# A change to a kernel

A Trainium2 kernel in raw Bass. Each change is traced through the code before it is run; then its result is given, and at the end why.

## The inputs

From the reference program:

~~~python
kernel_name = 'mk_vit_tower_d1_tok_img1024_r4_c922ec'
~~~

The reference program's inputs, by name, type and shape:

~~~text
x: float32 [64, 3, 96, 96]
L0_tok_W: float32 [256, 768]
L0_tok_b: float32 [256]
L0_attn_w_qkv: float32 [256, 768]
L0_attn_w_out: float32 [256, 256]
L0_attn_b_out: float32 [256]
L0_ffn_rW1: float32 [128, 256]
L0_ffn_rb1: float32 [128]
L0_ffn_ln_g: float32 [128]
L0_ffn_ln_b: float32 [128]
L0_ffn_rW2: float32 [8, 128]
L0_ffn_rb2: float32 [8]
L0_ffn_qW: float32 [8, 256, 256]
L0_ffn_qb: float32 [8, 256]
L0_ffn_kW: float32 [8, 256, 256]
L0_ffn_kb: float32 [8, 256]
L0_ffn_vW: float32 [8, 256, 256]
L0_ffn_vb: float32 [8, 256]
L0_ffn_oW: float32 [8, 256, 256]
L0_ffn_ob: float32 [8, 256]
~~~

## The kernel

This version passes the check below. Parts that the changes do not touch are left out, as marked.

~~~python
from contextlib import ExitStack
import numpy as np
import concourse.bass as bass
from concourse import mybir
F32 = mybir.dt.float32
BF16 = mybir.dt.bfloat16
U32 = mybir.dt.uint32
ALU = mybir.AluOpType
ACT = mybir.ActivationFunctionType
AX = mybir.AxisListType.X
IMAGES, CHANNELS, SIDE, PATCH = 64, 3, 96, 16
GRID = SIDE // PATCH
T = GRID * GRID
D = 256
HEADS, HD = 16, 16
NE = 8
RH = 128
P = 128
KC = D // P
BATCH = 16
NB = IMAGES // BATCH
PAIRS = BATCH // 2
HALF = PAIRS * T
TOK = BATCH * T
HG, HH = 4, 4
HT = HH * T
SLOT = 64
# ... lines 28 to 40 stand in the diff
def constants():
    t = np.zeros((P, CW), np.float32)
    row = np.arange(P)
    def put(name, a):
        lo, hi = CONSTS[name]
        t[:, lo:hi] = a
    put("ident", np.eye(P))
    put("negdiag", -(row[:, None] % SLOT == np.arange(T)[None]).astype(np.float32))
# ... lines 49 to 51 left out
    put("mean_d", 1.0 / D)
    put("mean_r", 1.0 / RH)
    put("same_image", valid[:, None] & valid[None] & (row[:, None] // SLOT == row[None] // SLOT))
    put("pick_image", row[:, None] == row[None] % 2)
    theta = (1.0 / np.float32(10000.0) ** (np.arange(0, HD, 2, dtype=np.float32) / np.float32(HD))).astype(np.float32)
    angle = np.outer(np.arange(T, dtype=np.float32), theta).astype(np.float32)
    angle = np.concatenate([angle, angle], axis=-1)[:, row % HD].T
    put("cos", np.cos(angle))
# ... lines 60 to 65 stand in the diff
    with ExitStack() as ctx:
        def sb(name, shape, dt=F32):
            return ctx.enter_context(nc.sbuf_tensor(name, shape, dt))
        gate_dram = nc.dram_tensor("gate_dram", (NE, NB, 2, HALF), F32).ap()
        ct = sb("ct", [P, CW])
        def const(name, rows=P):
            lo, hi = CONSTS[name]
            return ct[0:rows, lo:hi]
        same_image = sb("same_image", [P, P], BF16)
        tokb = sb("tokb", [P, KC])
# ... lines 76 to 80 left out
        rw1 = sb("rw1", [P, KC, RH])
        rw2 = sb("rw2", [RH, NE])
        rb2_row = sb("rb2_row", [1, NE])
        rvec = sb("rvec", [RH, 3])
        bias_all = sb("bias_all", [P, NE, 24])
        bias_cur = sb("bias_cur", [P, 24])
        bias_none = sb("bias_none", [P, 24])
        vbT = sb("vbT", [P, KC, NE])
        obias_col = sb("obias_col", [P, KC, NE])
        ob_nat = sb("ob_nat", [NE, D])
        obias = sb("obias", [NE, D])
# ... lines 92 to 99 stand in the diff
        QP = sb("QP", [P, 2, HG, PAIRS, P], BF16)
        Kb = sb("Kb", [P, HALF], BF16)
        VP = sb("VP", [P, PAIRS, HEADS, HD, 2])
        rowmax = sb("rowmax", [P, 4, HEADS])
        maxdiag = sb("maxdiag", [P, 4, HEADS, T], BF16)
        probs = sb("probs", [P, 2, HEADS, T])
        rsum = sb("rsum", [P, 2, HH, T])
        scale_o = sb("scale_o", [P, 2, HH, T])
        gate_rep = sb("gate_rep", [P, 2, PAIRS, T])
# ... lines 109 to 121 stand in the diff
        _at = [0]
        def small(*shape, dt=F32):
            n = int(np.prod(shape))
            a = KH_room[:, _at[0]:_at[0] + n]
            _at[0] += n
            a = a.bitcast(U32) if dt == U32 else a
            return a if len(shape) == 1 else a.rearrange("p (a b) -> p a b", a=shape[0]) if len(shape) == 2 else \
                a.rearrange("p (a b c) -> p a b c", a=shape[0], b=shape[1])
        lg, rs = small(4, NT, NE), small(4, NT)
        top, topi, topf = small(NT, 8), small(NT, 8, dt=U32), small(NT, 8)
        gsel, gates = small(2, NT, NE), small(NT, NE)
        bank = [ctx.enter_context(nc.psum_tensor(f"bank{i}", [P, 512], F32)) for i in range(8)]
# ... lines 134 to 145 stand in the diff
        half = lambda i: slice(i * HALF, (i + 1) * HALF)
        by_token = lambda a: a.rearrange("p (n t) -> p n t", t=T)
        def step(e, b):
            return S2 + e * NB + b
        @block.sync
        def _(sp):
            def load(dst, src, s):
                sp.dma_start(dst, src).then_inc(S[s], 16)
# ... lines 154 to 158 left out
            sp.wait_ge(S["x_loaded"], 16)
# ... lines 160 to 167 left out
            for b in range(2, NB):
                sp.wait_ge(S["x_loaded"], b * 16)
                sp.wait_ge(S["patch_done"], (b - 2) * 4 + 4)
                load(xpix[b % 2], pixels[b], "x_loaded")
            def regroup(s):
                sp.wait_ge(S["o_ready"], s * PAIRS + PAIRS)
# ... lines 174 to 186 left out
            for b in range(NB):
                regroup(b)
            load(wqk[:, 0], matrix(0, 0), "wqk_loaded")
            load(wqk[:, 1], matrix(0, 1), "wqk_loaded")
            load(wv[:], matrix(0, 2), "wv_loaded")
# ... lines 192 to 199 stand in the diff
                    s = step(e, b)
                    if isinstance(e, int) and e == 0 and b == 0:
                        load_gates(e, 1)
                    else:
                        regroup(s - 1)
                        if b < NB - 1:
                            load_gates(e, b + 1)
                        elif not last:
                            load_gates(e + 1, 0)
                    if b == 0 and not (isinstance(e, int) and e == 0):
                        sp.wait_ge(S["out_done"], s * 4)
                        load(wo[:], matrix(e, 3), "wo_loaded")
                    if b == NB - 2 and not last:
                        sp.wait_ge(S["q_done"], (s + 1) * HG + HG)
                        sp.wait_ge(S["k_done"], (s + 1) * HG + HG)
                        load(wqk[:, 0], matrix(e + 1, 0), "wqk_loaded")
                        load(wqk[:, 1], matrix(e + 1, 1), "wqk_loaded")
                    if b == NB - 1 and not last:
                        sp.wait_ge(S["v_done"], s * PAIRS + PAIRS)
# ... lines 219 to 224 left out
            for b in range(NB):
                sp.wait_ge(S["out_added"], step(NE - 1, b) * 4 + 4)
                load(out[b], h[:, b], "out_stored")
            sp.wait_ge(S["out_stored"], NB * 16)
        @block.tensor
        def _(pe):
            mm = nc.tensor.matmul
            ident = const("ident")
            def product(o, pairs):
# ... lines 234 to 266 stand in the diff
                    for e in range(NE):
                        last = product(bank[7][:, 400 + m * NE + e:401 + m * NE + e],
                                       [(oW_all[:, e, c, m * P:(m + 1) * P], vbT[:, c, e:e + 1]) for c in range(KC)])
                last.then_inc(S["obcol_mm"], 1)
                pe.wait_ge(S["obcol_copied"], 1)
                for m in range(KC):
                    last = nc.tensor.transpose(bank[7][0:NE, m * P:(m + 1) * P], obias_col[:, m, :], ident)
# ... lines 274 to 288 stand in the diff
                        pe.wait_ge(S["normed"], b * 4 + 4)
                        if b == 0:
                            pe.wait_ge(S["rope_w_loaded"], 6 * 16)
                    elif b == 0:
                        pe.wait_ge(S["wqk_loaded"], (s - S2) * (32 // NB) + 32)
                for t, (done, wait) in enumerate(zip(("q_done", "k_done"), waits)):
                    if wait:
                        pe.wait_ge(S[wait[0]], wait[1])
                    for w, o in ((wqk[:, t], proj[t]), (wrot[:, :, t * D:(t + 1) * D], maxb[t]))[:2 if rope else 1]:
                        for i in range(2):
                            last = product(o[i * 64:(i + 1) * 64, 0:HALF],
                                           [(w[:, c, g * 64:(g + 1) * 64], xn[:, b, c, half(i)]) for c in range(KC)])
                    last.then_inc(S[done], 1)
            def project_v(s, b, p, rope, wait):
                if wait:
                    pe.wait_ge(S[wait[0]], wait[1])
                if p == 0 and b == 0 and not rope:
                    pe.wait_ge(S["wv_loaded"], (s - S2) * (16 // NB) + 16)
                for i in range(2):
                    at = i * HALF + p * T
                    last = product(proj[p % 2][i * SLOT:i * SLOT + T, 0:D], [(xn[:, b, c, at:at + T], wv[:, c, :]) for c in range(KC)])
                last.then_inc(S["v_done"], 1)
            def project_out(s, b, j, wait, first):
                if j == 0:
                    pe.wait_ge(S["ot_loaded"], s * 64 + 64)
                    if b == 0 and not first:
                        pe.wait_ge(S["wo_loaded"], (s - S2) * (16 // NB) + 16)
# ... lines 316 to 320 left out
            def maxima(s, b, p):
                if p == 0:
                    pe.wait_ge(S["q_free"], s * HG + HG)
                    pe.wait_ge(S["k_prep"], s * HG + HG)
                    if isinstance(s, int) and s == 0:
                        pe.wait_ge(S["zeroed"], 6)
                for u in range(2):
                    if not (isinstance(s, int) and s == 0 and p == 0):
                        pe.wait_ge(S["max_ready"], s * 16 + 2 * p - 1 + u)
                    for k in range(2):
                        g = 2 * u + k
                        last = mm(maxb[u][:, k * HT:(k + 1) * HT], QP[:, b % 2, g, p, :], KH[:, b % 2, g, p, :], start=True, stop=True)
                    last.then_inc(S["max_mm"], 1)
            def scores(s, b, p):
                pe.wait_ge(S["maxdiag_ready"], s * PAIRS + p + 1)
                for u in range(2):
# ... lines 337 to 340 left out
                    for k in range(2):
                        g = 2 * u + k
                        last = mm(scb[u][:, k * HT:(k + 1) * HT], KP[:, b % 2, g, p, :], QH[:, b % 2, g, p, :], start=False, stop=k == 1)
                    last.then_inc(S["score_done"], 1)
            def values(s, p):
# ... lines 346 to 355 left out
                for g in range(HG):
                    last = mm(o[g * 32:(g + 1) * 32, HT:2 * HT], const("ones_pair"),
                              probs[:, p % 2, g * HH:(g + 1) * HH, :].rearrange("p h t -> p (h t)"), start=True, stop=True)
                last.then_inc(S["pv_done"], 1)
            def attend(s, b, follows, nxt, rope, out_prev, outs_before=False):
                n, nb = s + 1, nxt
                def outputs(j, *waits):
                    if nxt is None:
                        waits = (("v_free", s * PAIRS + 7), ("v_free", s * PAIRS + 8)) if j == 0 else \
                            (("out_added", (s - 1) * 4 + 1), ("out_added", (s - 1) * 4 + 2))
                    for k in range(2):
                        project_out(s - 1, (b - 1) % NB, j + k, waits[k], rope)
# ... lines 368 to 370 left out
                for p in range(PAIRS):
# ... lines 372 to 390 left out
                    if nxt is not None and p == 4:
                        project_v(n, nb, 0, rope, ("q_free", n * HG + HG))
                        project_v(n, nb, 1, rope, ("k_free", n * HG + HG))
                    if out_prev and p == 5:
                        outputs(0, ("v_free", n * PAIRS + 3), ("v_free", n * PAIRS + 4))
                    if nxt is not None and p == 6:
                        for q in (4, 5):
# ... lines 398 to 406 stand in the diff
                waits = (("out_added", (b - 2) * 4 + 3), ("out_added", (b - 2) * 4 + 4)) if b >= 2 else \
# ... lines 408 to 466 stand in the diff
                    nxt = (b + 1) % NB if not (last_one and b == NB - 1) else None
                    attend(s, b, not (first and b == 0), nxt, False, not (first and b == 0), not (first and b < 2))
            expert(0, True, False)
            with pe.Fori(1, NE - 1) as e:
                expert(e, False, False)
            expert(NE - 1, False, True)
            s = step(NE - 1, NB - 1)
            values(s, PAIRS - 1)
            for j in range(4):
                project_out(s, NB - 1, j, ("out_added", (s - 1) * 4 + 3 + j) if j < 2 else ("out_added", s * 4 + j - 1), False)
        @block.scalar
        def _(act):
# ... lines 479 to 509 stand in the diff
                if rope:
                    act.wait_ge(S["rope_q_ready"], b * HG + g + 1)
                else:
                    act.wait_ge(S["q_done"], s * HG + g + 1)
                for hh in range(HH):
                    act_f(QH[:, b % 2, g, :, hh * T:(hh + 1) * T], src, ACT.Identity,
                          bias=bias[:, g * HH + hh:g * HH + hh + 1], scale=hmask[:, hh:hh + 1])
                for i in range(2):
                    lo, hi = i * 64, (i + 1) * 64
                    last = act_f(QP[lo:hi, b % 2, g, :, i * SLOT:i * SLOT + T], src[lo:hi], ACT.Identity,
                                 bias=bias[lo:hi, 16 + g:17 + g], scale=1.0)
                last.then_inc(S["q_free"], 1)
            def copy_v(s, p):
                act.wait_ge(S["v_done"], s * PAIRS + p + 1)
                for i in range(2):
                    rows_ = slice(i * SLOT, i * SLOT + T)
                    last = act_f(VP[rows_, p, :, :, i], proj[p % 2][rows_, 0:D].rearrange("k (n d) -> k n d", d=HD), ACT.Copy)
                last.then_inc(S["v_free"], 1)
            def exps(s, p):
                for u in range(2):
# ... lines 530 to 532 left out
                    act_f(probs[:, p % 2, u * 8:(u + 1) * 8, :], scb[u][:, 0:2 * HT].rearrange("p (h t) -> p h t", t=T),
                          ACT.Exp, scale=HD ** -0.5).then_inc(S["exp_done"], 1)
            def attend(s, b, nxt):
                for p in range(PAIRS):
# ... lines 537 to 539 left out
                    if nxt is not None and p < HG:
                        if p == 0 and nxt == 0:
                            act.wait_ge(S["bias_ready"], (s + 1 - S2) // NB + 1 if isinstance(s, int) else bias_count[0])
                        prepare_q(s + 1, nxt, p, False)
                    if nxt is not None and p >= HG:
                        for q in range(2 * (p - HG), min(2 * (p - HG) + 2, PAIRS - 1)):
                            copy_v(s + 1, q)
            bias_count = [None]
            act.wait_ge(S["zeroed"], 6)
            for b in range(NB):
                for g in range(HG):
                    prepare_q(b, b, g, True)
# ... lines 552 to 578 stand in the diff
            for g in range(HG):
                prepare_q(S2, 0, g, False)
            for p in range(7):
                copy_v(S2, p)
            def expert(e, last_one):
# ... lines 584 to 591 left out
        def _(dve):
            v = nc.vector
            hmask = const("hmask")
            v.memset(bias_none[:], 0.0).then_inc(S["zeroed"], 1)
            dve.wait_ge(S["small_loaded"], NSMALL * 16)
            v.tensor_copy(same_image[:], const("same_image")).then_inc(S["cast_done"], 1)
            for g in range(HG):
# ... lines 599 to 630 stand in the diff
                for t, (done, dst, ready) in enumerate((("q_done", rope_q, "rope_q_ready"), ("k_done", rope_k, "rope_k_ready"))):
                    dve.wait_ge(S[done], s * HG + g + 1)
                    n = s * HG + g
                    if n:
                        dve.wait_ge(S[ready], n)
                    v.tensor_tensor(by_token(rope_a[:, t]), by_token(proj[t][:, 0:HALF]), cos, ALU.mult).then_inc(S["rope_part"], 1)
                    v.tensor_tensor(by_token(rope_b[:, t]), by_token(maxb[t][:, 0:HALF]), sin, ALU.mult).then_inc(S["rope_part"], 1)
                    dve.wait_ge(S["rope_part"], (n * 2 + t) * 2 + 2)
                    if t == 0 and n:
                        dve.wait_ge(S["q_free"], n)
                    if t == 1 and n:
                        dve.wait_ge(S["k_free"], n)
                    v.tensor_tensor(dst, rope_a[:, t], rope_b[:, t], ALU.add).then_inc(S[ready], 1)
                dve.wait_ge(S["rope_k_ready"], n + 1)
            def prepare_k(s, b, g, rope):
                src = by_token(rope_k if rope else proj[1][:, 0:HALF])
                bias = bias_none if rope else bias_cur
                if rope:
                    rope_sum(s, b, g)
                else:
                    dve.wait_ge(S["k_done"], s * HG + g + 1)
                for i in range(2):
                    lo, hi = i * 64, (i + 1) * 64
                    v.tensor_scalar(KP[lo:hi, b % 2, g, :, i * SLOT:i * SLOT + T], src[lo:hi], bias[lo:hi, 20 + g:21 + g], None, ALU.add)
                if not (isinstance(s, int) and s == 0 and g == 0):
                    dve.wait_ge(S["k_prep"], s * HG + g)
                v.tensor_scalar(by_token(Kb[:]), src, bias[:, 20 + g:21 + g], None, ALU.add).then_inc(S["k_free"], 1)
                dve.wait_ge(S["k_free"], s * HG + g + 1)
                for hh in range(HH):
                    last = v.tensor_scalar(KH[:, b % 2, g, :, hh * T:(hh + 1) * T], by_token(Kb[:]), hmask[:, hh:hh + 1], None, ALU.mult)
                last.then_inc(S["k_prep"], 1)
            def add_out(s, b, j, bias):
# ... lines 663 to 665 left out
                if bias is None:
                    last = v.tensor_tensor(hs, proj[j % 2][:, 0:HALF], hs, ALU.add)
                else:
                    last = v.scalar_tensor_tensor(out=hs, in0=proj[j % 2][:, 0:HALF], scalar=bias[:, m:m + 1], in1=hs,
                                                  op0=ALU.add, op1=ALU.add)
                last.then_inc(S["out_added"], 1)
# ... lines 672 to 678 left out
            def normalize(s, b, p, gated):
# ... lines 680 to 684 left out
                v.reciprocal(rsum[:, p % 2], o[:, HT:2 * HT].rearrange("p (h t) -> p h t", t=T)).then_inc(S["rsum_ready"], 1)
# ... lines 686 to 689 left out
                if gated:
                    if p == 0:
                        dve.wait_ge(S[f"gate_loaded{b % 2}"], (s - b - S2) * 16 + b // 2 * 32 + 32)
                    v.tensor_tensor(scale_o[:, p % 2], rsum[:, p % 2], gate_rep[:, b % 2, p:p + 1, :].to_broadcast([P, HH, T]),
                                    ALU.mult).then_inc(S["scale_ready"], 1)
                    dve.wait_ge(S["scale_ready"], n - S2 * PAIRS + 1)
                    factor = scale_o
                v.tensor_tensor(ON[:, :, p, :], o[:, 0:HT].rearrange("p (h t) -> p h t", t=T), factor[:, p % 2],
                                ALU.mult).then_inc(S["o_ready"], 1)
            def attend(s, b, follows, nxt, rope, out_prev):
# ... lines 700 to 705 left out
                for p in range(PAIRS):
# ... lines 707 to 716 left out
                    if nxt is not None and p < HG:
                        if p == 0 and nxt == 0:
                            dve.wait_ge(S["bias_ready"], bias_count[0])
# ... lines 720 to 723 left out
            dve.wait_ge(S["zeroed"], 6)
            for b in range(NB):
                for g in range(HG):
                    prepare_k(b, b, g, True)
                attend(b, b, False, None, True, b > 0)
# ... lines 729 to 751 stand in the diff
                ins.then_inc(S["gstep"], 1)
# ... lines 753 to 759 stand in the diff
            then(v.tensor_reduce(rs[:, 1], lg[:, 1], AX, ALU.add))
            then(v.reciprocal(rs[:, 2], rs[:, 1]))
            then(v.tensor_tensor(lg[:, 2], lg[:, 1], wide(rs[:, 2]), ALU.mult))
            for t in range(NT):
                last = v.max(top[:, t, :], lg[:, 2, t, :])
            then(last)
            for t in range(NT):
                last = v.max_index(topi[:, t, :], top[:, t, :], lg[:, 2, t, :])
            then(last)
            then(v.tensor_copy(topf[:], topi[:]))
            then(v.tensor_tensor(rs[:, 3], top[:, :, 0], top[:, :, 1], ALU.add))
            then(v.reciprocal(rs[:, 0], rs[:, 3]))
            iota = const("iota", RT).rearrange("p (t e) -> p t e", e=NE)
            for k in range(2):
                then(v.tensor_tensor(gsel[:, k], iota, wide(topf[:, :, k]), ALU.is_equal))
# ... lines 775 to 791 stand in the diff
                    nxt = (b + 1) % NB if not (last_one and b == NB - 1) else None
                    attend(step(e, b), b, not (first and b == 0), nxt, False, not (first and b == 0))
            expert(0, True, False)
            with dve.Fori(1, NE - 1) as e:
# ... lines 796 to 802 left out
        def _(pool):
# ... lines 804 to 810 left out
            pool.wait_ge(S["patch_done"], 4 * NB)
            g_.memset(KP[:, 1], 0.0).then_inc(S["zeroed"], 1)
            def diagonal(s, p):
# ... lines 814 to 816 left out
                g_.tensor_tensor(maxdiag[:, p % 4], rowmax[:, p % 4].unsqueeze(2).to_broadcast([P, HEADS, T]),
                                 const("negdiag").unsqueeze(1).to_broadcast([P, HEADS, T]), ALU.mult).then_inc(S["maxdiag_ready"], 1)
            def load_bias(e):
                src = bias_all[:, e] if isinstance(e, int) else bias_all[:, bass.ds(e, 1), :].rearrange("p o n -> p (o n)")
                g_.tensor_copy(bias_cur[:], src).then_inc(S["bias_ready"], 1)
# ... lines 822 to 826 left out
            def expert(e, last_one):
                for b in range(NB):
                    s = step(e, b)
                    for p in range(PAIRS):
                        diagonal(s, p)
                        if b == NB - 2 and p == 6 and not last_one:
                            pool.wait_ge(S["q_free"], (s + 1) * HG + HG)
                            pool.wait_ge(S["k_free"], (s + 1) * HG + HG)
# ... lines 835 to 871 left out
~~~

## The check

Each version is built for the chip and then run in the instruction-level simulator with its race detector on. The run must end, and the outputs must be finite and agree with the reference within bounds. A version can fail by a data race, a semaphore race, a deadlock, NaN or inf, wrong values, a read of memory that it has not written, or a refusal by the build. The simulator fills memory that was never written with NaN and refuses most reads of bytes that still belong to an earlier tile.

## Change 1, to the kernel above

~~~diff
--- before.py
+++ after.py
@@ -28,13 +28,15 @@
 PAD = SLOT - T
 S2 = NB
 FC = CHANNELS * PATCH * PATCH // P
+NU = NB * 2
+NQ = HALF // 4
 RT = 96
 NT = NB * TOK // RT
 EPS = 1e-5
 CONSTS = {}
 _at = 0
 for _n, _w in (("ident", P), ("negdiag", T), ("hmask", HH), ("ones_pair", 32), ("mean_d", P), ("mean_r", P),
-               ("same_image", P), ("pick_image", P), ("cos", T), ("sin", T), ("iota", NT * NE), ("ones", P), ("eps", 1)):
+               ("same_image", P), ("pick_image", P), ("cos", T), ("sin", T), ("iota", NT * NE), ("ones", P), ("eps", 1), ("spread", 4 * P)):
     CONSTS[_n] = (_at, _at + _w)
     _at += _w
 CW = _at
@@ -60,6 +62,7 @@
     put("sin", np.sin(angle) * np.where(row % HD < HD // 2, -1, 1)[:, None])
     put("iota", np.tile(np.arange(NE), NT)[None])
     put("ones", 1.0)
+    put("spread", np.repeat(row[:, None] == 32 * np.arange(4)[None], P, axis=1))
     put("eps", EPS)
     return t
 def build(nc, pixels, tokW, tokB, wqkv1, wrot1, wout1, bout1, rW1, rvecs, rW2, rb2, wts, qkb, vb, oW, ob, table, out):
@@ -92,8 +95,8 @@
         h = sb("h", [P, NB, KC, TOK])
         xn = sb("xn", [P, NB, KC, TOK])
         sq = sb("sq", [P, KC, TOK])
-        std = sb("std", [P, 2, HALF])
-        rstd = sb("rstd", [P, 2, HALF])
+        std = sb("std", [P, 4, NQ])
+        rstd = sb("rstd", [P, 4, NQ])
         QH = sb("QH", [P, 2, HG, PAIRS, HT])
         KP = sb("KP", [P, 2, HG, PAIRS, P])
         KH = sb("KH", [P, 2, HG, PAIRS, HT], BF16)
@@ -109,13 +112,13 @@
         ON = sb("ON", [P, HH, PAIRS, T])
         OT = sb("OT", [P, KC, TOK])
         rope_a, rope_b = sq[:, 0].rearrange("p (t n) -> p t n", t=2), sq[:, 1].rearrange("p (t n) -> p t n", t=2)
-        rope_q, rope_k = std[:, 0], std[:, 1]
+        rope_q, rope_k = (gate_rep[:, t].rearrange("p n t -> p (n t)") for t in range(2))
         def room(tile, t, n):
             return tile[:, t].rearrange("p g n t -> p (g n t)")[:, 0:n]
         xpix = [room(QH, t, FC * TOK).rearrange("p (c n) -> p c n", c=FC) for t in range(2)]
         oW_all = room(KP, 0, NE * KC * D).rearrange("p (e c n) -> p e c n", e=NE, c=KC)
         tokw = room(KP, 1, FC * D).rearrange("p (c n) -> p c n", c=FC)
-        gatesT = room(QH, 0, NB * TOK)[0:NE]
+        gatesT = [OT[0:NE].rearrange("p c n -> p (c n)"), sq[0:NE].rearrange("p c n -> p (c n)")]
         r = room(QH, 1, NB * TOK)
         rsq = room(QH, 1, 2 * NB * TOK)[:, NB * TOK:]
         KH_room = KH[0:RT, 1].rearrange("p g n t -> p (g n t)").bitcast(F32)
@@ -134,12 +137,12 @@
         proj, maxb, scb, valb = bank[0:2], bank[2:4], bank[4:6], bank[6:8]
         S = {n: ctx.enter_context(nc.semaphore(n)) for n in (
             "small_loaded oW_loaded rope_w_loaded cast_done zeroed bias_masked obcol_mm obcol_copied obias_tr obias_made "
-            "x_loaded patch_done h_ready mean_done centered squared var_done std_ready rstd_ready normed "
+            "x_loaded patch_done h_ready mean_done centered squared var_done std_ready rstd_ready rep_done normed "
             "bias_ready q_done q_free k_done k_free rope_part rope_q_ready rope_k_ready k_prep "
             "v_done v_free gate_loaded0 gate_loaded1 "
             "max_mm max_ready maxdiag_ready score_done exp_done pv_done rsum_ready scale_ready o_ready "
             "ot_loaded out_done out_added wqk_loaded wv_loaded wo_loaded "
-            "r_done r_ready rmean_done rcentered rsquared rvar_done rstd_done rrstd r_normed r_relu logit_done gstep gexp "
+            "r_done r_ready rmean_done rcentered rsquared rvar_done rstd_done rrstd rrep_done r_normed r_relu logit_done gstep gexp "
             "gates_ready gtr_done gtr_copied gate_stored gobias_done gobias_added out_stored").split()}
         block = ctx.enter_context(nc.Block())
         NSMALL = 10
@@ -192,8 +195,9 @@
             sp.wait_ge(S["out_done"], NB * 4)
             load(wo[:], matrix(0, 3), "wo_loaded")
             sp.wait_ge(S["gtr_copied"], NB * 2)
-            load(gate_dram.rearrange("e b i n -> e (b i n)"), gatesT, "gate_stored")
-            sp.wait_ge(S["gate_stored"], 16)
+            for k in range(2):
+                load(gate_dram[:, 2 * k:2 * k + 2].rearrange("e b i n -> e (b i n)"), gatesT[k], "gate_stored")
+            sp.wait_ge(S["gate_stored"], 32)
             load_gates(0, 0)
             def expert(e, last):
                 for b in range(NB):
@@ -234,33 +238,43 @@
                 for k, (lhsT, rhs) in enumerate(pairs):
                     last = mm(o, lhsT, rhs, start=(k == 0), stop=(k == len(pairs) - 1))
                 return last
-            def patches(b):
-                pe.wait_ge(S["x_loaded"], b * 16 + 16)
-                for j in range(4):
-                    i, m = j // 2, j % 2
+            def patches(b, i):
+                if i == 0:
+                    pe.wait_ge(S["x_loaded"], b * 16 + 16)
+                for m in range(2):
+                    j = i * 2 + m
                     if b:
                         pe.wait_ge(S["h_ready"], (b - 1) * 4 + j + 1)
                     product(bank[j][:, 0:HALF], [(tokw[:, c, m * P:(m + 1) * P], xpix[b % 2][:, c, half(i)]) for c in range(FC)])\
                         .then_inc(S["patch_done"], 1)
-            def means(n, b):
-                for i in range(2):
-                    u = n * 8 + b * 2 + i
-                    if n == 0:
-                        pe.wait_ge(S["h_ready"], b * 4 + i * 2 + 2)
-                    else:
-                        pe.wait_ge(S["out_added"], b * 4 + 4)
-                    if u >= 2:
-                        pe.wait_ge(S["centered"], (u - 1) * 2)
-                    product(bank[4 + i][:, 0:HALF], [(const("mean_d"), h[:, b, c, half(i)]) for c in range(KC)])\
-                        .then_inc(S["mean_done"], 1)
-            def variances(n, b):
-                for i in range(2):
-                    u = n * 8 + b * 2 + i
-                    pe.wait_ge(S["squared"], u + 1)
-                    if u >= 2:
-                        pe.wait_ge(S["std_ready"], u - 1)
-                    product(bank[6 + i][:, 0:HALF], [(const("mean_d"), sq[:, c, half(i)]) for c in range(KC)])\
-                        .then_inc(S["var_done"], 1)
+            def mean(n, u):
+                b, i, w = u // 2, u % 2, n * NU + u
+                if n == 0:
+                    pe.wait_ge(S["h_ready"], u * 2 + 2)
+                else:
+                    pe.wait_ge(S["out_added"], b * 4 + 4)
+                if w >= 2:
+                    pe.wait_ge(S["centered"], (w - 1) * 2)
+                product(bank[4 + i][:, 0:HALF], [(const("mean_d"), h[:, b, c, half(i)]) for c in range(KC)])\
+                    .then_inc(S["mean_done"], 1)
+            def variance_of(o, w, terms):
+                for k in range(4):
+                    last = product(o[k * 32:(k + 1) * 32, 0:NQ], [(w[:, 0:32], t[:, k * NQ:(k + 1) * NQ]) for t in terms])
+                return last
+            def spread(o, compact):
+                for k in range(4):
+                    last = mm(o[:, k * NQ:(k + 1) * NQ], const("spread")[:, k * P:(k + 1) * P], compact, start=True, stop=True)
+                return last
+            def variance(n, u):
+                i, w = u % 2, n * NU + u
+                pe.wait_ge(S["squared"], w + 1)
+                if w >= 2:
+                    pe.wait_ge(S["normed"], (w - 1) * 2)
+                variance_of(bank[6 + i], const("mean_d"), [sq[:, c, half(i)] for c in range(KC)]).then_inc(S["var_done"], 1)
+            def replicate(n, u):
+                i, w = u % 2, n * NU + u
+                pe.wait_ge(S["rstd_ready"], w + 1)
+                spread(bank[6 + i], rstd[:, i]).then_inc(S["rep_done"], 1)
             def output_bias():
                 pe.wait_ge(S["oW_loaded"], 16)
                 for m in range(KC):
@@ -274,15 +288,16 @@
                 last.then_inc(S["obias_tr"], 1)
                 pe.wait_ge(S["obias_made"], 1)
             pe.wait_ge(S["small_loaded"], NSMALL * 16)
-            patches(0)
+            for k in range(NU + 3):
+                if k < NU:
+                    patches(k // 2, k % 2)
+                if 0 <= k - 1 < NU:
+                    mean(0, k - 1)
+                if 0 <= k - 2 < NU:
+                    variance(0, k - 2)
+                if 0 <= k - 3 < NU:
+                    replicate(0, k - 3)
             output_bias()
-            for k in range(1, NB + 2):
-                if k < NB:
-                    patches(k)
-                if k <= NB:
-                    means(0, k - 1)
-                if k >= 2:
-                    variances(0, k - 2)
             def project_qk(s, b, g, rope, waits):
                 if g == 0:
                     if rope:
@@ -398,9 +413,9 @@
                             project_v(n, nb, q, rope, ("out_added", (s - 1) * 4 + q - 3) if out_prev else ("v_free", n * PAIRS + q - 1))
                     if nxt is not None and p == 7:
                         project_v(n, nb, 6, rope, ("out_added", (s - 1) * 4 + 3) if out_prev else ("v_free", n * PAIRS + 5))
-            def project_all(s, b, rope, waits):
-                for g in range(HG):
-                    project_qk(s, b, g, rope, waits if g == 0 else (("q_free", s * HG + g), ("k_free", s * HG + g)))
+            def project_rest(s, b, rope):
+                for g in range(1, HG):
+                    project_qk(s, b, g, rope, (("q_free", s * HG + g), ("k_free", s * HG + g)))
                 for p in range(7):
                     project_v(s, b, p, rope, (("q_free", "k_free")[p], s * HG + HG) if p < 2 else ("v_free", s * PAIRS + p - 1))
             for b in range(NB):
@@ -408,59 +423,65 @@
                     (("v_free", 7), ("v_free", 8)) if b else (None, None)
                 if b:
                     pe.wait_ge(S["max_ready"], b * 16)
-                project_all(b, b, True, waits)
+                project_qk(b, b, 0, True, waits)
+                project_rest(b, b, True)
                 attend(b, b, False, None, True, b > 0)
                 values(b, PAIRS - 1)
             s = NB - 1
             for j in range(4):
                 project_out(s, s, j, ("out_added", (s - 1) * 4 + 3 + j) if j < 2 else ("out_added", s * 4 + j - 1), True)
             pe.wait_ge(S["o_ready"], NB * PAIRS)
-            for k in range(NB + 1):
-                if k < NB:
-                    means(1, k)
-                if k:
-                    variances(1, k - 1)
-            for u in range(2 * NB):
-                b, i = u // 2, u % 2
-                pe.wait_ge(S["normed"], 16 + 4 * b + 4)
-                if u >= 2:
-                    pe.wait_ge(S["r_ready"], u - 1)
-                product(bank[i][:, 0:HALF], [(rw1[:, c, :], xn[:, b, c, half(i)]) for c in range(KC)]).then_inc(S["r_done"], 1)
-            for k in range(2 * NB + 2):
-                if k < 2 * NB:
-                    pe.wait_ge(S["r_ready"], k + 1)
-                    if k >= 2:
-                        pe.wait_ge(S["rcentered"], k - 1)
-                    mm(bank[2 + k % 2][:, 0:HALF], const("mean_r"), r[:, half(k)], start=True, stop=True).then_inc(S["rmean_done"], 1)
-                if k >= 2:
-                    u = k - 2
+            for k in range(NU + 7):
+                if k < NU:
+                    mean(1, k)
+                if 0 <= k - 1 < NU:
+                    variance(1, k - 1)
+                if 0 <= k - 2 < NU:
+                    replicate(1, k - 2)
+                if 0 <= k - 3 < NU:
+                    u = k - 3
+                    b, i = u // 2, u % 2
+                    pe.wait_ge(S["normed"], (NU + u + 1) * 2)
+                    if u >= 2:
+                        pe.wait_ge(S["rcentered"], u - 1)
+                    product(bank[i][:, 0:HALF], [(rw1[:, c, :], xn[:, b, c, half(i)]) for c in range(KC)]).then_inc(S["r_done"], 1)
+                if 0 <= k - 4 < NU:
+                    u = k - 4
+                    pe.wait_ge(S["r_ready"], u + 1)
+                    mm(bank[u % 2][:, 0:HALF], const("mean_r"), r[:, half(u)], start=True, stop=True).then_inc(S["rmean_done"], 1)
+                if 0 <= k - 5 < NU:
+                    u = k - 5
                     pe.wait_ge(S["rsquared"], u + 1)
                     if u >= 2:
-                        pe.wait_ge(S["rstd_done"], u - 1)
-                    mm(bank[4 + u % 2][:, 0:HALF], const("mean_r"), rsq[:, half(u)], start=True, stop=True).then_inc(S["rvar_done"], 1)
+                        pe.wait_ge(S["r_normed"], u - 1)
+                    variance_of(bank[2 + u % 2], const("mean_r"), [rsq[:, half(u)]]).then_inc(S["rvar_done"], 1)
+                if 0 <= k - 6 < NU:
+                    u = k - 6
+                    pe.wait_ge(S["rrstd"], u + 1)
+                    spread(bank[2 + u % 2], rstd[:, 2 + u % 2]).then_inc(S["rrep_done"], 1)
             for t in range(NT):
                 pe.wait_ge(S["r_relu"], t // 3 + 1)
-                o = bank[0][0:RT, t * NE:(t + 1) * NE]
+                o = bank[4][0:RT, t * NE:(t + 1) * NE]
                 mm(o, r[:, t * RT:(t + 1) * RT], rw2[:], start=True, stop=False)
                 last = mm(o, const("ones", 1)[:, 0:RT], rb2_row[:], start=False, stop=True)
             last.then_inc(S["logit_done"], 1)
+            project_qk(S2, 0, 0, False, (("rcentered", NU), None))
             pe.wait_ge(S["gates_ready"], 1)
-            for u in range(2 * NB):
-                if u >= 4:
-                    pe.wait_ge(S["gtr_copied"], u - 3)
+            for u in range(NU):
+                if u >= 2:
+                    pe.wait_ge(S["gtr_copied"], u - 1)
                 for t in range(3):
-                    last = nc.tensor.transpose(bank[u % 4][0:NE, t * RT:(t + 1) * RT], gates[:, u * 3 + t, :], ident[0:RT, 0:RT])
+                    last = nc.tensor.transpose(bank[2 + u % 2][0:NE, t * RT:(t + 1) * RT], gates[:, u * 3 + t, :], ident[0:RT, 0:RT])
                 last.then_inc(S["gtr_done"], 1)
+            project_rest(S2, 0, False)
             for n in range(4 * NB):
                 b, m, i = n // 4, n // 2 % 2, n % 2
                 pe.wait_ge(S["gtr_copied"], 2 * b + i + 1)
                 if n >= 4:
                     pe.wait_ge(S["gobias_added"], n - 3)
-                mm(bank[4 + n % 4][:, 0:HALF], obias[:, m * P:(m + 1) * P], gatesT[:, half(2 * b + i)],
+                mm(bank[4 + n % 4][:, 0:HALF], obias[:, m * P:(m + 1) * P], gatesT[b // 2][:, half(2 * (b % 2) + i)],
                    start=True, stop=True).then_inc(S["gobias_done"], 1)
             pe.wait_ge(S["gobias_added"], 4 * NB)
-            pe.wait_ge(S["gate_stored"], 16)
-            project_all(S2, 0, False, (("gtr_copied", 2 * NB), ("gtr_copied", 2 * NB)))
             def expert(e, first, last_one):
                 for b in range(NB):
                     s = step(e, b)
@@ -479,31 +500,29 @@
             act_f = nc.scalar.activation
             hmask = const("hmask")
             act.wait_ge(S["small_loaded"], NSMALL * 16)
-            def squares(n, b):
-                for i in range(2):
-                    u = n * 8 + b * 2 + i
-                    act.wait_ge(S["centered"], (u + 1) * 2)
-                    if u >= 2:
-                        act.wait_ge(S["var_done"], u - 1)
-                    act_f(sq[:, :, half(i)], xn[:, b, :, half(i)], ACT.Square).then_inc(S["squared"], 1)
-            def roots(n, b):
-                for i in range(2):
-                    u = n * 8 + b * 2 + i
-                    act.wait_ge(S["var_done"], u + 1)
-                    if u >= 2:
-                        act.wait_ge(S["rstd_ready"], u - 1)
-                    act_f(std[:, i], bank[6 + i][:, 0:HALF], ACT.Sqrt, bias=const("eps"), scale=1.0).then_inc(S["std_ready"], 1)
-            for k in range(NB + 2):
-                if k < NB:
-                    for j in range(4):
-                        i, m = j // 2, j % 2
-                        act.wait_ge(S["patch_done"], k * 4 + j + 1)
-                        act_f(h[:, k, m, half(i)], bank[j][:, 0:HALF], ACT.Identity, bias=tokb[:, m:m + 1], scale=1.0)\
+            def square(n, u):
+                b, i, w = u // 2, u % 2, n * NU + u
+                act.wait_ge(S["centered"], (w + 1) * 2)
+                if w >= 2:
+                    act.wait_ge(S["var_done"], w - 1)
+                act_f(sq[:, :, half(i)], xn[:, b, :, half(i)], ACT.Square).then_inc(S["squared"], 1)
+            def root(n, u):
+                i, w = u % 2, n * NU + u
+                act.wait_ge(S["var_done"], w + 1)
+                if w >= 2:
+                    act.wait_ge(S["rstd_ready"], w - 1)
+                act_f(std[:, i], bank[6 + i][:, 0:NQ], ACT.Sqrt, bias=const("eps"), scale=1.0).then_inc(S["std_ready"], 1)
+            for k in range(NU + 2):
+                if k < NU:
+                    b, i = k // 2, k % 2
+                    for m in range(2):
+                        act.wait_ge(S["patch_done"], k * 2 + m + 1)
+                        act_f(h[:, b, m, half(i)], bank[i * 2 + m][:, 0:HALF], ACT.Identity, bias=tokb[:, m:m + 1], scale=1.0)\
                             .then_inc(S["h_ready"], 1)
-                if 1 <= k <= NB:
-                    squares(0, k - 1)
-                if k >= 2:
-                    roots(0, k - 2)
+                if 0 <= k - 1 < NU:
+                    square(0, k - 1)
+                if 0 <= k - 2 < NU:
+                    root(0, k - 2)
             def prepare_q(s, b, g, rope):
                 src = by_token(rope_q if rope else proj[0][:, 0:HALF])
                 bias = bias_none if rope else bias_cur
@@ -552,27 +571,29 @@
                 for p in range(7):
                     copy_v(b, p)
                 attend(b, b, None)
-            for k in range(NB + 1):
-                if k < NB:
-                    squares(1, k)
-                if k:
-                    roots(1, k - 1)
-            for u in range(2 * NB):
-                act.wait_ge(S["r_done"], u + 1)
-                act_f(r[:, half(u)], bank[u % 2][:, 0:HALF], ACT.Identity, bias=rvec[:, 0:1], scale=1.0).then_inc(S["r_ready"], 1)
-            for k in range(2 * NB + 1):
-                if k < 2 * NB:
-                    act.wait_ge(S["rcentered"], k + 1)
-                    act_f(rsq[:, half(k)], r[:, half(k)], ACT.Square).then_inc(S["rsquared"], 1)
-                if k:
-                    u = k - 1
+            for k in range(NU + 7):
+                if k < NU:
+                    square(1, k)
+                if 0 <= k - 1 < NU:
+                    root(1, k - 1)
+                if 0 <= k - 3 < NU:
+                    u = k - 3
+                    act.wait_ge(S["r_done"], u + 1)
+                    act_f(r[:, half(u)], bank[u % 2][:, 0:HALF], ACT.Identity, bias=rvec[:, 0:1], scale=1.0).then_inc(S["r_ready"], 1)
+                if 0 <= k - 4 < NU:
+                    u = k - 4
+                    act.wait_ge(S["rcentered"], u + 1)
+                    act_f(rsq[:, half(u)], r[:, half(u)], ACT.Square).then_inc(S["rsquared"], 1)
+                if 0 <= k - 5 < NU:
+                    u = k - 5
                     act.wait_ge(S["rvar_done"], u + 1)
                     if u >= 2:
                         act.wait_ge(S["rrstd"], u - 1)
-                    act_f(std[:, u % 2], bank[4 + u % 2][:, 0:HALF], ACT.Sqrt, bias=const("eps"), scale=1.0).then_inc(S["rstd_done"], 1)
-            for u in range(2 * NB):
-                act.wait_ge(S["r_normed"], u + 1)
-                act_f(r[:, half(u)], r[:, half(u)], ACT.Relu, bias=rvec[:, 2:3], scale=rvec[:, 1:2]).then_inc(S["r_relu"], 1)
+                    act_f(std[:, 2 + u % 2], bank[2 + u % 2][:, 0:NQ], ACT.Sqrt, bias=const("eps"), scale=1.0).then_inc(S["rstd_done"], 1)
+                if 0 <= k - 6 < NU:
+                    u = k - 6
+                    act.wait_ge(S["r_normed"], u + 1)
+                    act_f(r[:, half(u)], r[:, half(u)], ACT.Relu, bias=rvec[:, 2:3], scale=rvec[:, 1:2]).then_inc(S["r_relu"], 1)
             act.wait_ge(S["gstep"], 2)
             act_f(lg[:, 1], lg[:, 0], ACT.Exp).then_inc(S["gexp"], 1)
             act.wait_ge(S["bias_ready"], 1)
@@ -599,32 +620,35 @@
                 for hh in range(HH):
                     last = v.tensor_scalar(bias_all[:, :, g * HH + hh], bias_all[:, :, 16 + g], hmask[:, hh:hh + 1], None, ALU.mult)
             last.then_inc(S["bias_masked"], 1)
+            def center(n, u):
+                b, i, w = u // 2, u % 2, n * NU + u
+                dve.wait_ge(S["mean_done"], w + 1)
+                for c in range(KC):
+                    v.tensor_tensor(xn[:, b, c, half(i)], h[:, b, c, half(i)], bank[4 + i][:, 0:HALF],
+                                    ALU.subtract).then_inc(S["centered"], 1)
+            def invert(n, u):
+                i, w = u % 2, n * NU + u
+                dve.wait_ge(S["std_ready"], w + 1)
+                if w >= 2:
+                    dve.wait_ge(S["rep_done"], w - 1)
+                v.reciprocal(rstd[:, i], std[:, i]).then_inc(S["rstd_ready"], 1)
+            def scale(n, u):
+                b, i, w = u // 2, u % 2, n * NU + u
+                dve.wait_ge(S["rep_done"], w + 1)
+                for c in range(KC):
+                    xs = xn[:, b, c, half(i)]
+                    v.tensor_tensor(xs, xs, bank[6 + i][:, 0:HALF], ALU.mult).then_inc(S["normed"], 1)
+            for k in range(1, NU + 3):
+                if 0 <= k - 1 < NU:
+                    center(0, k - 1)
+                if 0 <= k - 2 < NU:
+                    invert(0, k - 2)
+                if 0 <= k - 3 < NU:
+                    scale(0, k - 3)
             dve.wait_ge(S["obcol_mm"], 1)
             v.tensor_copy(obias_col[:].rearrange("p m e -> p (m e)"), bank[7][:, 400:400 + KC * NE]).then_inc(S["obcol_copied"], 1)
             dve.wait_ge(S["obias_tr"], 1)
             v.tensor_tensor(obias[:], bank[7][0:NE, 0:D], ob_nat[:], ALU.add).then_inc(S["obias_made"], 1)
-            def center(n, b):
-                for i in range(2):
-                    dve.wait_ge(S["mean_done"], n * 8 + b * 2 + i + 1)
-                    for c in range(KC):
-                        v.tensor_tensor(xn[:, b, c, half(i)], h[:, b, c, half(i)], bank[4 + i][:, 0:HALF],
-                                        ALU.subtract).then_inc(S["centered"], 1)
-            def scale(n, b):
-                for i in range(2):
-                    u = n * 8 + b * 2 + i
-                    dve.wait_ge(S["std_ready"], u + 1)
-                    if u >= 2:
-                        dve.wait_ge(S["normed"], (u - 1) * 2)
-                    v.reciprocal(rstd[:, i], std[:, i]).then_inc(S["rstd_ready"], 1)
-                    dve.wait_ge(S["rstd_ready"], u + 1)
-                    for c in range(KC):
-                        xs = xn[:, b, c, half(i)]
-                        v.tensor_tensor(xs, xs, rstd[:, i], ALU.mult).then_inc(S["normed"], 1)
-            for k in range(1, NB + 2):
-                if k <= NB:
-                    center(0, k - 1)
-                if k >= 2:
-                    scale(0, k - 2)
             def rope_sum(s, b, g):
                 cos = const("cos").unsqueeze(1).to_broadcast([P, PAIRS, T])
                 sin = const("sin").unsqueeze(1).to_broadcast([P, PAIRS, T])
@@ -729,23 +753,27 @@
                 normalize(b, b, PAIRS - 1, False)
             for j in range(4):
                 add_out(NB - 1, NB - 1, j, bout)
-            for k in range(NB + 1):
-                if k < NB:
+            for k in range(NU + 7):
+                if k < NU:
                     center(1, k)
-                if k:
-                    scale(1, k - 1)
-            for k in range(2 * NB + 1):
-                if k < 2 * NB:
-                    dve.wait_ge(S["rmean_done"], k + 1)
-                    v.tensor_tensor(r[:, half(k)], r[:, half(k)], bank[2 + k % 2][:, 0:HALF], ALU.subtract).then_inc(S["rcentered"], 1)
-                if k:
-                    u = k - 1
+                if 0 <= k - 1 < NU:
+                    invert(1, k - 1)
+                if 0 <= k - 2 < NU:
+                    scale(1, k - 2)
+                if 0 <= k - 4 < NU:
+                    u = k - 4
+                    dve.wait_ge(S["rmean_done"], u + 1)
+                    v.tensor_tensor(r[:, half(u)], r[:, half(u)], bank[u % 2][:, 0:HALF], ALU.subtract).then_inc(S["rcentered"], 1)
+                if 0 <= k - 5 < NU:
+                    u = k - 5
                     dve.wait_ge(S["rstd_done"], u + 1)
                     if u >= 2:
-                        dve.wait_ge(S["r_normed"], u - 1)
-                    v.reciprocal(rstd[:, u % 2], std[:, u % 2]).then_inc(S["rrstd"], 1)
-                    dve.wait_ge(S["rrstd"], u + 1)
-                    v.tensor_tensor(r[:, half(u)], r[:, half(u)], rstd[:, u % 2], ALU.mult).then_inc(S["r_normed"], 1)
+                        dve.wait_ge(S["rrep_done"], u - 1)
+                    v.reciprocal(rstd[:, 2 + u % 2], std[:, 2 + u % 2]).then_inc(S["rrstd"], 1)
+                if 0 <= k - 6 < NU:
+                    u = k - 6
+                    dve.wait_ge(S["rrep_done"], u + 1)
+                    v.tensor_tensor(r[:, half(u)], r[:, half(u)], bank[2 + u % 2][:, 0:HALF], ALU.mult).then_inc(S["r_normed"], 1)
             done = [0]
             def then(ins):
                 done[0] += 1
@@ -753,7 +781,7 @@
                 dve.wait_ge(S["gstep"], done[0])
             wide = lambda a: a.unsqueeze(2).to_broadcast([RT, NT, NE])
             dve.wait_ge(S["logit_done"], 1)
-            logits = bank[0][0:RT, 0:NT * NE].rearrange("p (t e) -> p t e", e=NE)
+            logits = bank[4][0:RT, 0:NT * NE].rearrange("p (t e) -> p t e", e=NE)
             then(v.tensor_reduce(rs[:, 0], logits, AX, ALU.max))
             then(v.tensor_tensor(lg[:, 0], logits, wide(rs[:, 0]), ALU.subtract))
             dve.wait_ge(S["gexp"], 1)
@@ -775,17 +803,18 @@
                 then(v.tensor_tensor(gsel[:, k], gsel[:, k], wide(top[:, :, k]), ALU.mult))
             then(v.tensor_tensor(lg[:, 3], gsel[:, 0], gsel[:, 1], ALU.add))
             v.tensor_tensor(gates[:], lg[:, 3], wide(rs[:, 0]), ALU.mult).then_inc(S["gates_ready"], 1)
-            for u in range(2 * NB):
+            dve.wait_ge(S["bias_ready"], 1)
+            prepare_k(S2, 0, 0, False)
+            for u in range(NU):
                 dve.wait_ge(S["gtr_done"], u + 1)
-                v.tensor_copy(gatesT[:, half(u)], bank[u % 4][0:NE, 0:HALF]).then_inc(S["gtr_copied"], 1)
+                v.tensor_copy(gatesT[u // 4][:, half(u % 4)], bank[2 + u % 2][0:NE, 0:HALF]).then_inc(S["gtr_copied"], 1)
+            for g in range(1, HG):
+                prepare_k(S2, 0, g, False)
             for n in range(4 * NB):
                 b, m, i = n // 4, n // 2 % 2, n % 2
                 dve.wait_ge(S["gobias_done"], n + 1)
                 hs = h[:, b, m, half(i)]
                 v.tensor_tensor(hs, bank[4 + n % 4][:, 0:HALF], hs, ALU.add).then_inc(S["gobias_added"], 1)
-            dve.wait_ge(S["bias_ready"], 1)
-            for g in range(HG):
-                prepare_k(S2, 0, g, False)
             def expert(e, first, last_one):
                 bias_count[0] = e + 2
                 for b in range(NB):
~~~

### Trace

1. The hunks, in order.
- Constants: adds NU=8, NQ=72 and a 512-column "spread" table.
- std/rstd shrink to [P,4,72].
- rope_q/rope_k move to gate_rep; gatesT moves to OT and sq.
- New semaphores rep_done and rrep_done.
- SP stores the gates in two DMAs.
- PE: patches, mean, compact variance and replicate are pipelined per half; `output_bias()` moves behind that loop. The router uses banks 0-3, logits use bank 4, and the S2 projection is split.
- ACT: per-half loops.
- DVE: center/invert/scale, router loop, early `prepare_k`, new gatesT copies.

2. Space and the spread operand. CW grows by 512·4 = 2048 bytes. std and rstd together shrink from 4608 to 2304 bytes, so net use falls by 256. `np.repeat(row == 32*arange(4), P, axis=1)` is [128,512], and block k has ones only on row 32k. With `spread[:, k*P:(k+1)*P]` as lhsT, every output row equals `compact[32k]`. `variance_of` puts quarter k on partitions 32k..32k+31, so the values match. Its four outputs lie in different quadrants, and their `start` flags clear only their own quadrants by the Trainium skill's PSUM page. Closed.

3. Moved aliases. gate_rep[:, t] holds 8·36 = 288 floats, equal to HALF. `load_gates(0, 0)` follows `gate_stored` at 32, long after the rope. OT and sq on 8 rows hold 2·576 = 1152 = 4·288 each; u=7 goes to gatesT[1][:, 864:1152]. The DRAM slices 0:2 and 2:4 match u//4. The last project_out reads of OT precede `out_added`, and the variance reads of sq precede gates_ready. The next regroup into OT needs the S2 `o_ready`, which DVE issues after `gobias_added`. Closed. The removed PE wait on `gate_stored` protected QH room 0, which no longer holds gates.

4. First pipeline, progress. At k=0 PE runs patches(0). At k=2 it runs patches(2), mean(1), variance(0); ACT does h(2), square(1), root(0); DVE does center(1), invert(0). center(1) precedes both square(1) and invert(0), so nothing loops. At k=4 variance(2) needs squared 3 and normed 2; scale(0) at DVE k=3 provides the latter. At k=10 PE reaches replicate(7) and DVE reaches scale(7). Counts match: patch_done is 2k+m+1 and mean waits h_ready 2u+2.

5. First pipeline, bank 6+i. variance w waits `normed` at (w-1)*2, which means scale w-2 has read its bank. Spread waits rstd_ready w+1, which follows std_ready and so root's read. std is reused after rstd_ready w-1, and rstd after rep_done w-1. scale's read of xn follows center's write through squared, var_done, std_ready, rstd_ready and rep_done. Closed within the loop.

6. Loop end against `output_bias`. Who still reads bank 7 when that function starts? The last trip k=10 is `replicate(0, 7)`, i=1, which writes `bank[7][:, 0:288]` and raises rep_done to 8. DVE then runs `scale(0, 7)`: `dve.wait_ge(S["rep_done"], 8)` and two tensor_tensor reads of `bank[6 + i][:, 0:HALF]`, bank 7 on all 128 partitions. They raise normed to 15 and 16.

On PE the next code is `output_bias()`: `pe.wait_ge(S["oW_loaded"], 16)`, then products into `bank[7][:, 400 + m * NE + e:401 + m * NE + e]`, M=128, all quadrants. Is there a wait on normed 15 or 16 between? PE's last normed wait is in variance(0, 7): (7-1)*2 = 12, covering scale up to u=5. replicate(7) waits only rstd_ready 8, whose reciprocal precedes scale(7). oW_loaded comes from a DMA; SP's order for it is left out, but no printed wait of SP is on normed. The first products are therefore unordered with scale(0, 7).

Columns 0:288 and 400:416 are disjoint bytes. The Trainium skill's PSUM page says a TensorE write and a VectorE access to one bank and quadrant at once raise a collision, disjoint columns included. Both streams are released by the same rep_done event, so overlap is likely unless the oW load is late.

7. Remaining part of `output_bias`. The transposes into `bank[7][0:NE, 0:256]` overlap scale's bytes, but wait for obcol_copied, an instruction issued behind scale(7) on DVE's FIFO queue. That part closes; the 32 matmuls before obcol_mm do not. The earlier placement ran after patches(0), before any variance used bank 7, so it lacked this conflict.

8. Router pipeline, progress. At trip k every PE item needs only ACT/DVE results from trip k-1: variance k-1 uses square k-1, replicate k-2 uses invert k-2, r(k-3) uses scale k-3, rmean k-4 uses r_ready k-3, rvar k-5 uses rsquared k-4, and spread k-6 uses rrstd k-5. Then center k, square k, root k-1, invert k-1 chain forward. rcentered k-3 precedes rsquared k-3 on ACT and the roots after it. No cycle; k=14 finishes u=7 for spread, scaling and relu.

9. Router banks. r_done u≥2 waits rcentered u-1, so the center of u-2 has left bank u%2. rmean rewrites that bank after r_ready u+1, which is ACT's read. Bank 2+u%2 waits r_normed u-1 before rvar. Its spread waits rrstd, after the root. Logits in bank 4 wait r_relu, downstream of every n=1 center that reads bank 4. Closed.

10. Expert entry. project_qk(S2,0,0) writes banks 0 and 1 after rcentered 8, the last reader of both. Gate transposes use banks 2 and 3 after gates_ready, behind all r_normed reads; reuse waits gtr_copied u-1. prepare_k(S2,0,0) writes KP/KH slot 0, while router scratch is KH slot 1. project_rest starts at g=1 with q_free/k_free 17. gobias writes banks 4-7 after gtr_copied, after DVE's logits reads. Pool's bias load is left out, but ACT and DVE awaited it before too. Closed.

11. Weighing. The traced waits make progress and the arithmetic agrees. The one open access is PE's write to bank 7 in `output_bias()` beside DVE's scale(0, 7) read. No printed wait orders them and both start from rep_done 8. The forecast is a PSUM bank conflict, with doubt only over whether disjoint columns of one bank are reported and when oW arrives.

Verdict before the run: it fails with a data race (chance of passing: 32 in 100).

### Result

The version failed with a data race.

~~~text
PsumBankConflict: PSUM bank conflict (core 0): DVE READ(bank7) and the earlier PE WRITE(bank7) both use PSUM bank 7, partitions 0-31, and nothing orders them: the earlier instruction is PE instruction #218 and engine DVE is only synchronized with PE instructions through #208.
Prior Instruction I-588 :  PE Matmult out=[dt.float32@bank7_set+404:[[512, 128], [1, 1]]] in=[dt.float32@vbT_set+12:[[16, 128], [1, 1]], dt.float32@KP_set+2304:[[8192, 128], [1, 128]]] start_tensor_calc=False stop_tensor_calc=True tile_size=(128, 128) tile_position=(0, 0) 
Current Instruction I-9979 : DVE TensorTensor wait:S[rep_done]>=8 out=[dt.float32@xn_set+3744:[[4608, 128], [1, 288]]] in=[dt.float32@xn_set+3744:[[4608, 128], [1, 288]], dt.float32@bank7_set:[[512, 128], [1, 288]]] op=AluOpType.mult  update:S[normed]++1
~~~

## Trying a fix

Step 6 found it: PE #218 is the `output_bias()` product into `bank7` column 404 (m=0, e=4), against DVE's `scale(0, 7)` read released by `rep_done` 8; PE's last `normed` wait is 12. PE must wait for `normed` 16 before the first product.

~~~diff
--- before.py
+++ after.py
@@ -278,4 +278,5 @@
             def output_bias():
                 pe.wait_ge(S["oW_loaded"], 16)
+                pe.wait_ge(S["normed"], 2 * NU)
                 for m in range(KC):
                     for e in range(NE):
~~~

`normed` reaches 16 when both reads of bank 7 in `scale(0, 7)` are complete, so every product in `output_bias()` follows them. DVE needs only `rep_done` 8 for that and reaches `obcol_mm` afterwards, so no cycle arises. No space or semaphore is added. The count cannot exceed 16 before the second pass. The remaining risk is a hidden fault in the router, the moved aliases or left-out lines; printed waits order those accesses. Chance of passing: 85 in 100.

The patched version passed the check.

The run confirms that `normed` at 16 ends the bank 7 conflict, with no later fault reported; the patched version was not run on a chip. The wait cures the fault and gives up only the overlap of the 32 matmuls with `scale(0, 7)`. "PE must wait" is too strong: a bank whose readers PE has already awaited would also do. "printed waits order those accesses" cannot hold for left-out lines, so that part was a guess.

## Why change 1 failed

The deciding rule, in the message and in the Trainium skill's PSUM page, goes by bank and quadrant: disjoint columns of one bank give no protection. Before the change `pe.wait_ge(S["obias_made"], 1)` kept the later variances off bank 7 until DVE had finished with the borrowed columns.

A chip would be harmed too if the accesses overlap: that page reports an error status and wrong read data for TensorE writes against VectorE reads.

The trace in hindsight. The forecast was right, by the real cause, and step 6 decided it. The result settles step 11's doubt: disjoint columns of one bank are reported. The pass of the patched version bears out the cause.

Step 8 is false where it says that k=14 finishes u=7: the last item is guarded by `0 <= k - 6 < NU`, so u=7 finishes at k=13 and trip 14 runs nothing, which is harmless. Steps 6 and 11 are false where they say that both streams start from `rep_done` 8: only DVE waits for it, while PE's own spread raises it and PE goes on in program order once `oW_loaded` is 16. The verdict does not rest on either slip.

Step 6 rested partly on the left-out order of SP's `oW_loaded` load, and its "overlap is likely" is a guess about timing. Step 10 rested on Pool's left-out bias load.

To carry over. When a block that borrows a PSUM bank is moved behind a pipelined loop, compare the waits that its engine has passed by then with the last access to that bank, read or write, by another engine, counting by bank and quadrant rather than by columns.
